# Seven-product block matmul layers, top-two routing and a short gated recurrence

A Trainium2 kernel in raw Bass, and a series of changes to it. Each change is traced through the code, then its result is given.

The kernel walks nine layers (`NN`) of seven block products with four tiles each, in the order of `TILES`. Every fp32 operand of these products is split into a rounded float32r part and a remainder on the scalar and vector engines, and the tensor engine adds three matmuls per operand pair into the five `main` PSUM banks. The scalar and vector engines evict those banks into SBUF, while DMAs load, save and reload blocks in nine shared places. `logits` fills `lgp` for the routing, `aggregate` sums routed rows into `acc`, and `last_product`, a Silu gate and the recurrence result `y8` form the first eight output rows. Raw semaphores order the engines and the DMAs: each engine keeps its own `Waits` record, and the `counts` tables give the value that belongs to many of the steps.

## The inputs

The reference program's inputs, by name, type and shape:

~~~text
L0_attn_u: float32 [4, 1024, 1024]
L0_attn_a: float32 [1024]
L0_attn_b: float32 [1024]
L0_attn_c: float32 [1024]
L0_attn_d: float32 [1024]
L0_attn_gate_w: float32 [1024, 1024]
L0_attn_gate_b: float32 [1024]
L0_attn_d_lr_u: float32 [1024, 4]
L0_attn_d_lr_v: float32 [4, 1024]
L0_ffn_w1: float32 [1024, 1024]
L0_ffn_w3: float32 [1024, 1024]
L0_ffn_w2: float32 [1024, 1024]
L0_ffn_wr: float32 [8, 1024]
~~~

## The kernel

This version passes the check below. Parts that the changes do not touch are left out, as marked.

~~~python
from contextlib import ExitStack
import concourse.bass as bass
from concourse import mybir
P = 128
D = 1024
KT = D // P
TOK = 4096
SEQ = 1024
UT = 1024
HT = 512
E = 8
RANK = 4
EPS = 1e-5
Q = 32
NQ = P // Q
QC = D // NQ
NU = 4
GATE = 4
L2 = 5
NN = L2 + NU
BATCH = (1, 2, 0, 3)
RAW = 2
SOURCE = {L2: 2, L2 + 1: 3, L2 + 2: 0, L2 + 3: 1}
FOLDED = tuple(n for n in SOURCE if SOURCE[n] < RAW)
JOBS = [(u, r) for u in (2, 3, 0, 1) for r in range(KT)] + [("wr", 0)]
JOBS += [("w1", r) for r in range(KT)]
PLACES = 9
BANKS = 5
# ... lines 29 to 31 left out
ALU = mybir.AluOpType
ACT = mybir.ActivationFunctionType
AX = mybir.AxisListType
CA, CB, CC, CD, CG, CU, CV, CW, CN = 0, 8, 16, 24, 32, 40, 72, 104, 360
CHAINS = ((0, 1), (2,), (3, 4), (5, 6))
CHAINS0 = ((0, 1), (3,), (2,), (4,), (5, 6))
OUT_OF = {1: (0, 0), 4: (1, 0), 5: (1, 1), 6: (0, 1)}
AT_OF = {v: k for k, v in OUT_OF.items()}
BLK = {"a": (0, 0), "c": (1, 0), "b": (0, 1), "d": (1, 1)}
LO_PLACE = ("l0", "l1", "f", "b", "c", "a", "d")
X_FROM = ("a", "c", "f", "b", "c", "a", "d")
PLACE = (
# ... lines 44 to 57 left out
    dict(a=(0, 45), c=(4, 45), h0=(2, 46), l0=(6, 46), b=(8, 47), d=(1, 47), h1=(5, 48), l1=(3, 48), f=(7, ("p", 6)),
         p=(2, 49), h2=(6, 49), h3=(5, 50), h4=(3, 50), h5=(6, 51), h6=(7, 51)),
    dict(a=(5, 52), c=(8, 52), h0=(3, 53), l0=(4, 53), b=(6, 54), d=(0, 54), h1=(7, 55), l1=(1, 55), f=(2, ("p", 7)),
         p=(3, 56), h2=(4, 56), h3=(7, 57), h4=(1, 57), h5=(4, 58), h6=(2, 58)),
)
TAIL, TAIL_AFTER = 7, 59
ROW_OF = tuple(Q * q + (0 if q % 2 else Q - E) for q in range(NQ))
class Waits:
    def __init__(self, eng):
        self.eng = eng
        self.seen = {}
    def wait_ge(self, sem, value):
        if value > self.seen.get(id(sem), 0):
            self.seen[id(sem)] = value
            self.eng.wait_ge(sem, value)
def counts(*names):
    return {name: k + 1 for k, name in enumerate(names)}
# ... lines 75 to 82 left out
def chains(n):
    return CHAINS if n else CHAINS0
def order(n):
    return [i for c in chains(n) for i in c]
def rank(n, i):
    return 7 * n + order(n).index(i)
def layer_of(n):
    return 0 if n < GATE else 1 if n == GATE else 2
TILES = [(n, p, j) for n in range(NN) for p in range(7) for j in range(4)]
# ... lines 92 to 94 left out
HI = counts(*((0, i) for i in (2, 4, 5, 6)), *((n, i) for n in range(1, NN) for i in range(7)))
LO = HI
TS = counts(*((0, k) for k in (2, 4, 1)), *((n, k) for n in range(1, NN) for k in (1, 2, 4, 3)))
SS = counts(*((0, k) for k in (1, 2, 4)), *((w, k) for w in (1, 2) for k in (1, 3, 2, 4)))
WH = counts(*((0, p) for p in (4, 2, 5, 6)), *((1, p) for p in range(5)), (2, 0), (1, 5), (2, 1), (1, 6),
            *((2, p) for p in range(2, 7)))
WO = counts(*((0, p) for p in (2, 4, 5, 6)), *((w, p) for w in (1, 2) for p in range(7)))
LN = counts(*((n, b) for n in range(RAW, GATE) for b in "acbd"))
LQ = counts(*((n, b) for n in range(GATE) for b in "acbd"))
FOLD = counts(*((n, b) for n in FOLDED for b in "acbd"))
PH = counts(*((n, i) for n in range(L2, NN - 1) for i in (1, 4, 5, 6)), *((NN - 1, i) for i in (4, 5, 1, 6)))
GX = counts(*((i, j) for i in OUT_OF for j in range(4)))
MV = counts(*(2 * u + h for u in (2, 3, 0, 1) for h in range(2)))
BACK = (counts(*range(RAW, GATE)), counts(*range(RAW, GATE), *((n, h) for n in FOLDED for h in range(2))))
PIECES = {"a": 4, "c": 2}
PART = counts(*((b, k) for b in "ac" for k in range(PIECES[b])))
HALVES = (slice(0, 2), slice(2, 4))
def program(nc, x, xT, xa, wB, w11, w1, wr, w2T, small, out):
# ... lines 113 to 130 left out
    xh_d = nc.dram_tensor("xh_d", (2, 2, P, 4, HT), F32).ap()
    H_d = nc.dram_tensor("H_d", (NU, 2, 2, P, 4, HT), F32).ap()
    sw_d = nc.dram_tensor("sw_d", (E, 1), F32).ap()
    mv_d = nc.dram_tensor("mv_d", (2 * NU, 2, HT), F32).ap()
    with ExitStack() as ctx:
        def sb(name, shape, dt=F32):
            return ctx.enter_context(nc.sbuf_tensor(name, shape, dt))
        def ps(name, shape):
            return ctx.enter_context(nc.psum_tensor(name, shape, F32))
        def sem(name):
            return ctx.enter_context(nc.semaphore(name))
        def both(name):
            with nc.sbuf_tensor(name + "f", [P, 4, HT], F32) as f:
                pass
            return f, sb(name + "r", [P, 4, HT], F32R)
        with nc.sbuf_tensor("w2f", [P, KT, D], F32) as w2f:
            pass
        W = [(both(f"wh{p}"), both(f"wl{p}")) for p in range(7)]
        X = []
        for q in range(PLACES):
            if q == TAIL:
                with nc.sbuf_tensor("tail", [P, 4, HT], F32) as tail:
# ... lines 153 to 155 left out
        u3 = sb("u3", [P, 4, HT])
        rows = sb("rows", [P, 2, D])
        bcs = [sb(f"bc{h}", [P, 2, HT]) for h in range(2)]
        cst = sb("cst", [P, CN])
        L = sb("L", [P, TOK // P, E])
        lg = sb("lg", [P, KT * Q])
        mhalf = sb("mhalf", [P, 4])
        iota = sb("iota", [P, E])
        mvu = sb("mvu", [P, 2 * NU, Q])
        nm = sb("nm", [P, 1])
        acs = sb("acs", [P, 2 * NU, 2, 4])
        ws = sb("ws", [P, KT])
        wrs = sb("wrs", [P, 1])
# ... lines 169 to 178 left out
        mvs = sb("mvs", [P, Q])
        def w_f(p, part):
            return W[p][part][0][:, :, :]
        def w_r(p, part):
            return W[p][part][1][:, :, :]
        def w_from(w, p):
            return {0: w_f(2, 1), 1: w_f(6, 1), 2: w_f(6, 0)}.get(p, w_f(p, 1)) if w == 0 else w_f(p, 1)
        def piece(buf, c0, m, n):
            return buf[:, c0:c0 + m * n].rearrange("p (m n) -> p m n", n=n)
# ... lines 188 to 195 left out
        dl, th = routes[:, 896:928], routes[:, 928:960]
        tag = routes[:, 960:992]
        Gt, Gi, pr = piece(st0, 128, KT, E), piece(st0, 192, KT, E), piece(st0, 256, KT, RANK)
        xt = rows[:, :, :].rearrange("p a n -> p (a n)").rearrange("p (t n) -> p t n", n=HT)
        wr32 = cst[:, CW:CW + KT * Q].rearrange("p (k e) -> p k e", e=Q)
        tb = tail[:, :, :].rearrange("p a n -> p (a n)")
        o32 = [tb[:, c + Q:c + 5 * Q] for c in (0, 5 * Q)]
        y8, x8, fin = tb[:, 512:768], tb[:, 768:1024], tb[:, 1024:1280]
        gate8 = u3[:, 0, 0:QC]
        yt = lg[:, 0:KT * Q].rearrange("p (k e) -> p k e", e=Q)
        main = [ps(f"main{i}", [P, HT]) for i in range(BANKS)]
        lgp = [ps(f"lgp{i}", [P, HT]) for i in range(2)]
        spare = ps("spare", [P, HT])
        acc = [lgp[1], spare]
        s_row = [sem(f"s_row{i}") for i in range(2)]
        s_pl = [sem(f"s_pl{i}") for i in range(PLACES)]
        s_wl = [sem(f"s_wl{i}") for i in range(7)]
        s_cst = sem("s_cst")
        s_po = sem("s_po")
        s_pz = sem("s_pz")
        s_xs = [sem(f"s_xs{b}") for b in "acbd"]
        s_ln = sem("s_ln")
        s_dv = sem("s_dv")
        s_hi = sem("s_hi")
        s_lo = sem("s_lo")
        s_t = sem("s_t")
        s_x0 = {b: [sem(f"s_x0{b}{k}") for k in range(PIECES[b])] for b in "ac"}
        s_w0 = {b: [sem(f"s_w0{b}{k}") for k in range(PIECES[b])] for b in "ac"}
        s_xh0 = sem("s_xh0")
        s_xo0 = sem("s_xo0")
        s_wh0 = sem("s_wh0")
        s_wo0 = sem("s_wo0")
        s_wc = sem("s_wc")
        s_td = sem("s_td")
        s_hq = sem("s_hq")
        s_lz = sem("s_lz")
# ... lines 232 to 274 left out
        s_fm = sem("s_fm")
        s_fe = sem("s_fe")
        s_fin = sem("s_fin")
        s_cp = sem("s_cp")
        s_out = sem("s_out")
        rows8 = [slice(Q * q, Q * q + E) for q in range(NQ)]
        last8 = [slice(r, r + E) for r in ROW_OF]
        def job_buf(q):
            return rows[:, q % 2, :]
        def job_loaded(on, q):
            on.wait_ge(s_row[q % 2], 16 * (q // 2 + 1))
        def job_done(on, q):
            on.wait_ge(s_st2, q + 1)
        def part(v, b, k):
            m = 4 // PIECES[b]
            return v[:, k * m:(k + 1) * m, :]
        def xf(n, name):
            return X[PLACE[n][name][0]][0][:, :, :]
        def xr(n, name):
            return X[PLACE[n][name][0]][1][:, :, :]
        def in_group(v, q):
            return v.rearrange("p (j q i) -> p q j i", q=NQ, i=Q)[:, q, :, :]
        def done(g):
            return 4 * (g + 1)
        def vacated(on, n, name):
# ... lines 300 to 306 left out
            elif was == "T1":
                on.wait_ge(s_t, TS[(0, 1)])
                on.wait_ge(s_lq, LQ[(0, "b")])
            elif isinstance(was, tuple):
                for j in range(4):
# ... lines 312 to 314 left out
        def raw_in(on, n, b):
            if n == 0 and b in "ac":
                for s in s_x0[b]:
                    on.wait_ge(s, 16)
            elif RAW <= n < GATE:
                on.wait_ge(s_ln, LN[(n, b)])
            elif n in FOLDED:
                on.wait_ge(s_fs, FOLD[(n, b)])
            else:
                loaded_in(on, n, b)
        def loaded_in(on, n, b):
            q, v = loads[(n, b)]
            on.wait_ge(s_pl[q], v)
        def x_in(on, n, i):
            on.wait_ge(s_lo, LO[(n, i)])
        def w_in(on, w, i):
            if w == 0 and i < 2:
                b = "ac"[i]
                on.wait_ge(s_wo0, PART[(b, PIECES[b] - 1)])
            elif w == 0 and i == 3:
                on.wait_ge(s_wz, 2)
            else:
                on.wait_ge(s_wo, WO[(w, i)])
        def part_in(on, b, k):
            on.wait_ge(s_xo0, PART[(b, k)])
            on.wait_ge(s_wo0, PART[(b, k)])
        def mm(n, i, j):
            return 4 * rank(n, i) + j + 1
        def pv(n, i, j):
            return 20 * n + 4 * (i - 2) + j + 1
# ... lines 345 to 348 left out
        def c_buf(n, i, j):
            if i == 1 and n >= L2:
                return xf(n, "p")[:, j, :]
            if i in (1, 5):
                return u3[:, j, :]
            if i == 6:
                return s1[:, j, :]
            return xf(n, "o")[:, j, :] if n < L2 else xt[:, j, :]
# ... lines 357 to 391 left out
        turned_at = {(0, 6, 0): 4, (1, 1, 1): 5, (2, 1, 3): 6, (2, 5, 1): 7, (3, 1, 3): 0, (3, 2, 3): 1, (3, 3, 3): 2,
                     (3, 5, 1): 3}
        back_at = {(0, 6, 1): (2, 0), (1, 1, 2): (2, 1), (2, 2, 0): (3, 0), (2, 5, 2): (3, 1)}
        save_at = {(1, 4, 3): "a", (1, 5, 2): "c", (2, 0, 1): "b", (2, 1, 0): "d"}
        ending = [bank[(NN - 1, 6, j)] for j in range(4)]
        FB = [b for b in range(BANKS) if b not in ending][0]
        fb_user = {}
        for t, b in bank.items():
            fb_user[b] = t
        block = ctx.enter_context(nc.Block())
        @block.sync
        def _(eng):
            on = Waits(eng)
# ... lines 405 to 419 left out
            def sums_back():
                on.wait_ge(s_sws, 16)
                eng.dma_start(sw[:, :], sw_d.rearrange("e o -> (o e)").partition_broadcast(P)).then_inc(s_swl, 16)
            def first_block(b, k):
                src = xa[k] if b == "a" else part(xT[BATCH[0], 1, 0], b, k)
                eng.dma_start(part(xf(0, b), b, k), src).then_inc(s_x0[b][k], 16)
            def first_weights(b, k):
                src = w11[k] if b == "a" else part(wB[0, 0, 1], b, k)
                eng.dma_start(part(w_from(0, "ac".index(b)), b, k), src).then_inc(s_w0[b][k], 16)
            def weights(w, p, o, k):
                if w:
                    on.wait_ge(s_mm, done(7 * ((GATE, L2)[w - 1] - 1) + p))
                eng.dma_start(w_f(p, 1), wB[w, o - 1, k - 1]).then_inc(s_wl[p], 16)
            def load(n, b):
# ... lines 434 to 440 left out
                else:
# ... lines 442 to 444 left out
                    src = H_d[u, kh, h]
                eng.dma_start(xf(n, b), src).then_inc(s_pl[loads[(n, b)][0]], 16)
            def save(b):
                raw_in(on, RAW, b)
# ... lines 449 to 490 left out
            for t in range(4, len(TILES)):
# ... lines 492 to 551 left out
                if (n, p, j) in save_at:
                    save(save_at[(n, p, j)])
                if n == NN - 1:
                    if at == (3, 0):
                        on.wait_ge(s_oz, 1)
                        for q in range(NQ):
                            eng.dma_start(x8[last8[q], :], x[0:E, q * QC:(q + 1) * QC]).then_inc(s_x8, 16)
                    if at == (3, 1):
                        on.wait_ge(s_mm, done(7 * (NN - 1) + 1))
                        for r in range(2):
                            eng.dma_start(w2f[:, 4 * r:4 * r + 4, :],
                                          w2T.rearrange("(k p) n -> p k n", p=P)[:, 4 * r:4 * r + 4, :]).then_inc(s_w2, 16)
                    if at == (3, 2):
                        on.wait_ge(s_oz, 1)
                        on.wait_ge(s_yt, 1)
                        for q in range(NQ):
                            for g in range(NQ):
                                eng.dma_start(y8[last8[q], :].rearrange("e (k c) -> e k c", c=P)[:, :, Q * g:Q * (g + 1)],
                                              yt[rows8[g], 2 * q:2 * q + 2, :]).then_inc(s_ye, 16)
            on.wait_ge(s_fin, 1)
            eng.dma_start(out[0:E, 0:2 * QC].rearrange("e (q c) -> q e c", c=QC),
                          fin[ROW_OF[0]:ROW_OF[0] + 2 * E, :]).then_inc(s_out, 16)
            on.wait_ge(s_cp, 16 * (TOK // P))
            on.wait_ge(s_out, 16 * 2)
        @block.gpsimd
        def _(eng):
            on = Waits(eng)
            eng.memset(mhalf[:, :], -0.5).then_inc(s_po, 1)
            eng.iota(iota[:, :], pattern=[[-1, E]], base=E, channel_multiplier=0,
                     allow_small_or_imprecise_dtypes=True).then_inc(s_po, 1)
            eng.memset(mvu[:, :, 8:Q], 0.0).then_inc(s_po, 1)
            count = [3]
            def link(ins):
                count[0] += 1
                ins.then_inc(s_po, 1)
                on.wait_ge(s_po, count[0])
            def deviations(s):
                job_done(on, 4 * MV[s] - 1)
                eng.tensor_scalar(mvu[:, s, 0:4], acs[:, s, 0, :], 1.0 / D, None, ALU.mult)
                link(eng.tensor_scalar(mvu[:, s, 4:8], acs[:, s, 1, :], 1.0 / D, EPS, ALU.mult, ALU.add))
                eng.tensor_tensor(mvu[:, s, 4:8], mvu[:, s, 4:8], mhalf[:, :], ALU.pow).then_inc(s_mv, 1)
            for s in MV:
                deviations(s)
            on.wait_ge(s_ln, LN[(GATE - 1, "d")])
            eng.memset(Pz, 0.0).then_inc(s_pz, 1)
            eng.memset(y[:, :, E:Q], 0.0).then_inc(s_y, 1)
            on.wait_ge(s_mm, done(TAIL_AFTER))
            eng.memset(tb[:, 0:D + QC], 0.0).then_inc(s_oz, 1)
        @block.scalar
        def _(eng):
            on = Waits(eng)
            count = [0]
            def link(ins):
                count[0] += 1
                ins.then_inc(s_ac, 1)
                on.wait_ge(s_ac, count[0])
            on.wait_ge(s_po, 1)
            eng.activation(nm[:, :], mhalf[:, 0:1], ACT.Silu)
            def row_sums(q):
                job_loaded(on, q)
                of, r = JOBS[q]
                buf = job_buf(q)
                if of == "w1":
                    eng.activation(buf, buf, ACT.Copy, accum_out=ws[:, r:r + 1]).then_inc(s_st2, 1)
                    return
                if of == "wr":
                    eng.activation(buf[0:E, :], buf[0:E, :], ACT.Copy, accum_out=wrs[0:E, :]).then_inc(s_st2, 1)
                    return
                total, square = (acs[:, 2 * of + r // 4, e, r % 4:r % 4 + 1] for e in range(2))
                link(eng.activation(buf, buf, ACT.Copy, accum_out=total))
                link(eng.activation(nm[:, :], total, ACT.Copy, scale=-1.0 / D))
                eng.activation(buf, buf, ACT.Square, bias=nm[:, 0:1], accum_out=square).then_inc(s_st2, 1)
            def first_block(b, k):
                on.wait_ge(s_x0[b][k], 16)
                eng.activation(part(xr(0, "h" + "01"[b == "c"]), b, k), part(xf(0, b), b, k), ACT.Copy).then_inc(s_xh0, 1)
            def first_weights(b, k):
                p = "ac".index(b)
                on.wait_ge(s_w0[b][k], 16)
                if (b, k) == ("a", 0):
                    eng.activation(w_r(0, 0)[:, 0, 0:2 * P], w_from(0, 0)[:, 0, 0:2 * P], ACT.Copy).then_inc(s_wc, 1)
                    eng.activation(w_r(0, 0)[:, 0, 2 * P:HT], w_from(0, 0)[:, 0, 2 * P:HT], ACT.Copy).then_inc(s_wh0, 1)
                    return
                eng.activation(part(w_r(p, 0), b, k), part(w_from(0, p), b, k), ACT.Copy).then_inc(s_wh0, 1)
            def high3(e):
                vacated(on, 0, "h3")
# ... lines 637 to 646 left out
            def high(n, i):
# ... lines 648 to 650 left out
                else:
                    on.wait_ge(s_t, TS[(n, {2: 2, 3: 3, 4: 4, 5: 1}[i])])
                eng.activation(xr(n, f"h{i}"), xf(n, x_from(n, i)), ACT.Copy).then_inc(s_hi, 1)
            def weights(w, p):
                if p in (0, 1, 4):
# ... lines 656 to 661 left out
            def evict(n, i, j):
                bk = main[bank[(n, i, j)]][:, :]
                if i == 0:
                    on.wait_ge(s_mm, mm(n, i, j))
                    if n:
                        c_gone(on, n - 1, 6, j)
                    eng.activation(s1[:, j, :], bk, ACT.Copy).then_inc(s_pa, 1)
                elif (n, i) == (0, 3):
                    on.wait_ge(s_mm, mm(n, i, j))
                    c_gone(on, 0, 1, j)
                    eng.activation(u3[:, j, :], bk, ACT.Copy).then_inc(s_p3, 1)
                elif i == 1:
                    on.wait_ge(s_mm, mm(n, i, j))
                    if n >= L2:
                        vacated(on, n, "p")
                    elif n:
                        c_gone(on, n - 1, 5, j)
                    if n == GATE:
                        on.wait_ge(s_hb, 1)
                        eng.activation(c_buf(n, i, j), bk, ACT.Tanh, bias=hb[:, j:j + 1], scale=0.5).then_inc(s_pa, 1)
                    elif n < RAW:
                        eng.activation(c_buf(n, i, j), bk, ACT.Copy).then_inc(s_pa, 1)
                    else:
                        eng.activation(c_buf(n, i, j), bk, ACT.Silu).then_inc(s_pa, 1)
                elif i in OUT_OF and n >= RAW:
                    on.wait_ge(s_pv, pv(n, i, j))
                    c, o = c_buf(n, i, j), OUT_OF[i][0]
                    if n == GATE:
                        on.wait_ge(s_hb, 1)
                        eng.activation(c, c, ACT.Tanh, bias=hb[:, 4 * o + j:4 * o + j + 1], scale=0.5).then_inc(s_sl, 1)
                    else:
                        eng.activation(c, c, ACT.Silu).then_inc(s_sl, 1)
            def store(n, i, j):
                if n < GATE and i in OUT_OF:
                    c_ready(on, n, i, j)
                    o, h = OUT_OF[i]
                    eng.dma_start(H_d[n, o, h, :, j, :], c_buf(n, i, j)).then_inc(
                        s_ss[j] if i == 6 else s_sg[j] if i == 4 else s_su[j], 16)
            for k in range(PIECES["a"]):
                first_block("a", k)
                first_weights("a", k)
            first_block("c", 0)
            first_weights("c", 0)
            first_block("c", 1)
            for j in range(4):
                evict(0, 0, j)
# ... lines 708 to 712 left out
            for t in range(4, len(TILES)):
# ... lines 714 to 749 left out
                if at == (0, 0) and n == GATE:
                    on.wait_ge(s_cst, 16)
                    eng.activation(hb[:, :], cst[:, CG:CG + KT], ACT.Copy, scale=0.5).then_inc(s_hb, 1)
                    eng.activation(aa[:, :], cst[:, CA:CA + KT], ACT.Tanh).then_inc(s_hb, 1)
                if at == (1, 0) and n == GATE:
                    on.wait_ge(s_dl, 1)
# ... lines 756 to 788 left out
                        weights(n - 3, 5)
                    if at == (4, 0):
                        weights(n - 3, 6)
                if (n, p, j) in job_at:
                    row_sums(job_at[(n, p, j)])
            evict(NN - 1, 6, 3)
            on.wait_ge(s_fm, 1)
            eng.activation(gate8, main[FB][:, 0:QC], ACT.Silu).then_inc(s_fe, 1)
            on.wait_ge(s_fin, 1)
            eng.dma_start(out[0:E, 2 * QC:4 * QC].rearrange("e (q c) -> q e c", c=QC),
                          fin[ROW_OF[2]:ROW_OF[2] + 2 * E, :]).then_inc(s_out, 16)
        @block.tensor
        def _(eng):
            on = Waits(eng)
            def three(o, sh, sl_, mh, ml, first, last):
                eng.matmul(o, sh, mh, start=first, stop=False, skip_group_check=True)
                eng.matmul(o, sh, ml, start=False, stop=False, skip_group_check=True)
                return eng.matmul(o, sl_, mh, start=False, stop=last, skip_group_check=True)
            def warm(idle, times):
                on.wait_ge(s_one, 1)
                for q in range(times):
                    eng.matmul(idle[:, q % 4 * P:(q % 4 + 1) * P], ones, ones, start=True, stop=True)
            def first_product(k):
                xh, xl = xr(0, "h0"), xr(0, "l0")
                wh, wl = w_r(0, 0), w_r(0, 1)
                out_of = [main[bank[(0, 0, j)]][:, :] for j in range(4)]
                js = [slice(j * P, (j + 1) * P) for j in range(4)]
                if k == 0:
                    on.wait_ge(s_xh0, PART[("a", 0)])
                    for j in range(4):
                        if j < 2:
                            on.wait_ge(s_wc, 1)
                        else:
                            on.wait_ge(s_wh0, PART[("a", 0)])
                        eng.matmul(out_of[j], wh[:, k, js[j]], xh[:, k, :], start=True, stop=False, skip_group_check=True)
                    on.wait_ge(s_xo0, PART[("a", 0)])
                    for j in range(4):
                        eng.matmul(out_of[j], wh[:, k, js[j]], xl[:, k, :], start=False, stop=False, skip_group_check=True)
                    on.wait_ge(s_wo0, PART[("a", 0)])
                    for j in range(4):
                        eng.matmul(out_of[j], wl[:, k, js[j]], xh[:, k, :], start=False, stop=False, skip_group_check=True)
                    return
                part_in(on, "a", k)
                for j in range(4):
                    ins = three(out_of[j], wh[:, k, js[j]], wl[:, k, js[j]], xh[:, k, :], xl[:, k, :], False, False)
                    if k == 3:
                        ins.then_inc(s_mm, 1)
            def second_product(k):
                xh, xl = xr(0, "h1"), xr(0, "l1")
                wh, wl = w_r(1, 0), w_r(1, 1)
                part_in(on, "c", k * PIECES["c"] // 4)
                for j in range(4):
                    bank_free(on, 0, 1, j)
                    js = slice(j * P, (j + 1) * P)
                    ins = three(main[bank[(0, 1, j)]][:, :], wh[:, k, js], wl[:, k, js], xh[:, k, :], xl[:, k, :],
                                False, k == 3)
                    if k == 3:
                        ins.then_inc(s_mm, 1)
            def product(n, i, j):
                w = layer_of(n)
# ... lines 849 to 857 left out
                for k in range(4):
# ... lines 859 to 864 left out
                    else:
                        ins = three(o, xh[:, k, js], xl[:, k, js], wh[:, k, :], wl[:, k, :], first, last)
                ins.then_inc(s_mm, 1)
            def logits(n, b):
                kh, h = BLK[b]
                on.wait_ge(s_cst, 16)
                raw_in(on, n, b)
                if n and kh == 0:
                    on.wait_ge(s_rt, 2 * n + h - 1)
                for k in range(4):
                    for q in range(NQ):
                        ins = eng.matmul(lgp[h][Q * q:Q * (q + 1), 0:P].rearrange("p (j i) -> p j i", i=Q),
                                         wr32[:, 4 * kh + k, :], in_group(xf(n, b)[:, k, :], q),
                                         start=(kh == 0 and k == 0), stop=(kh == 1 and k == 3))
                ins.then_inc(s_lq, 1)
            def aggregate(n, i, of):
                o, h = OUT_OF[i]
                on.wait_ge(s_pz, 2)
                on.wait_ge(s_rt, 2 * NU)
                u = SOURCE[n]
                for j in of:
                    c_ready(on, n, i, j)
                    for q in range(NQ):
                        ins = eng.matmul(acc[o][Q * q:Q * (q + 1), 0:P].rearrange("p (k i) -> p k i", i=Q),
                                         Pz[:, 8 * u + 4 * h + j, :], in_group(c_buf(n, i, j), q),
                                         start=(n == L2 and h == 0 and j == 0), stop=(n == NN - 1 and h == 1 and j == 3))
                return ins
            def last_product(o):
                on.wait_ge(s_w2, 32)
                on.wait_ge(s_ft, 2 - o)
                on.wait_ge(s_pv, pv(*fb_user[FB]))
                for k in range(4 * o, 4 * o + 4):
                    for q in range(NQ):
                        c = Q * (k + 1 + k // 4) - (ROW_OF[q] - Q * q)
                        ins = eng.matmul(main[FB][Q * q:Q * (q + 1), 0:QC], tb[:, c:c + Q], w2f[:, k, q * QC:(q + 1) * QC],
                                         start=(k == 4), stop=(k == 3))
                return ins
            warm(spare, 16)
            for k in range(4):
                first_product(k)
            for k in range(4):
                second_product(k)
            for t in range(7, len(TILES)):
                n, p, j = TILES[t]
# ... lines 909 to 912 left out
                    if at == (1, 3):
                        for b in "acbd":
                            logits(0, b)
                if n in (1, 2, 3) and at == (0, 3):
                    for b in "acbd":
                        logits(n, b)
                if n == L2 and at == (3, 2):
                    on.wait_ge(s_um, 1)
                    on.wait_ge(s_one, 1)
                    on.wait_ge(s_rt, 2 * NU)
                    eng.matmul(lgp[0][:, 0:RANK], ones, prs[:, :], start=True, stop=True).then_inc(s_at, 1)
                if n > L2 and at == (0, 1):
                    for i in (1, 4, 5, 6):
                        aggregate(n - 1, i, range(4)).then_inc(s_ph, 1)
            for i in (4, 5, 1, 6):
                aggregate(NN - 1, i, range(4)).then_inc(s_ph, 1)
            last_product(1)
            last_product(0).then_inc(s_fm, 1)
        @block.vector
        def _(eng):
            on = Waits(eng)
            count = [0]
            def link(ins):
                count[0] += 1
                ins.then_inc(s_dv, 1)
                on.wait_ge(s_dv, count[0])
            def tt(o, a, b, op):
                return eng.tensor_tensor(o, a, b, op)
            def stats_turned(s):
                on.wait_ge(s_mv, MV[s])
                on.wait_ge(s_po, 3)
                if MV[s] > 1:
                    on.wait_ge(s_mvd, 16 * NQ * (MV[s] - 1))
                eng.transpose(mvs[:, :], mvu[:, s, :]).then_inc(s_mvs, 1)
            def first_block(b, k):
                on.wait_ge(s_xh0, PART[(b, k)])
                h = "01"[b == "c"]
                tt(part(xr(0, "l" + h), b, k), part(xf(0, b), b, k), part(xr(0, "h" + h), b, k).bitcast(F32),
                   ALU.subtract).then_inc(s_xo0, 1)
            def first_weights(b, k):
                on.wait_ge(s_wh0, PART[(b, k)])
                if (b, k) == ("a", 0):
                    on.wait_ge(s_wc, 1)
                p = "ac".index(b)
                tt(part(w_r(p, 1), b, k), part(w_from(0, p), b, k), part(w_r(p, 0), b, k).bitcast(F32),
                   ALU.subtract).then_inc(s_wo0, 1)
            def difference(e):
                for b in "bd":
                    raw_in(on, 0, b)
                of = HALVES[e]
                tt(xf(0, "f")[:, of, :], xf(0, "d")[:, of, :], xf(0, "b")[:, of, :], ALU.subtract).then_inc(s_td, 1)
            def low3(e):
                on.wait_ge(s_hq, e + 1)
                vacated(on, 0, "l3")
                of = HALVES[e]
                tt(xr(0, "l3")[:, of, :], xf(0, "f")[:, of, :], xr(0, "h3")[:, of, :].bitcast(F32),
                   ALU.subtract).then_inc(s_lz, 1)
            def weights_difference(e):
                for s in s_w0["a"]:
                    on.wait_ge(s, 16)
                on.wait_ge(s_wl[5], wloads[(0, 5)])
                of = HALVES[e]
                tt(w_f(3, 1)[:, of, :], w_f(2, 1)[:, of, :], w_f(5, 1)[:, of, :], ALU.subtract).then_inc(s_sd, 1)
            def low_weights3(e):
                on.wait_ge(s_wq, e + 1)
                of = HALVES[e]
                tt(w_r(3, 1)[:, of, :], w_f(3, 1)[:, of, :], w_r(3, 0)[:, of, :].bitcast(F32), ALU.subtract).then_inc(s_wz, 1)
            def normalize(n, b):
                h = BLK[b][1]
# ... lines 982 to 984 left out
                link(tt(xf(n, b), xf(n, b), mean, ALU.subtract))
                tt(xf(n, b), xf(n, b), rstd, ALU.mult).then_inc(s_ln, 1)
            def fold(n, b):
                kh, h = BLK[b]
# ... lines 989 to 996 left out
                link(ins)
                tt(v, v, rstd, ALU.mult).then_inc(s_fd, 1)
            def low(n, i):
                on.wait_ge(s_hi, HI[(n, i)])
# ... lines 1001 to 1109 left out
            def evict(n, i, j):
                if i < 2 or (n, i) == (0, 3):
                    return
                bk = main[bank[(n, i, j)]][:, :]
                on.wait_ge(s_mm, mm(n, i, j))
                old = s1[:, j, :]
                dst = old
                if i == 2:
                    on.wait_ge(s_pa, pa(n, 0, j))
                elif i == 3:
                    on.wait_ge(s_pv, pv(n, 2, j))
                    if n < L2:
                        c_gone(on, n, 1, j)
                    else:
                        c_gone(on, n - 1, 5, j)
                    dst = u3[:, j, :]
                elif i == 4:
                    if n < L2:
                        vacated(on, n, "o")
                    elif n == L2:
                        on.wait_ge(s_gx, 16)
                    else:
                        c_gone(on, n - 1, 4, j)
                    dst = c_buf(n, 4, j)
                    if n == 0:
                        on.wait_ge(s_pv, pv(0, 3, j))
                        old = u3[:, j, :]
                elif i == 5:
                    old = u3[:, j, :]
                    dst = old
                    on.wait_ge(s_pv, pv(n, 3, j))
                tt(dst, old, bk, ALU.add).then_inc(s_pv, 1)
            def upper(j):
                on.wait_ge(s_p3, j + 1)
                on.wait_ge(s_pv, pv(0, 2, j))
                tt(u3[:, j, :], u3[:, j, :], s1[:, j, :], ALU.add).then_inc(s_pv, 1)
            def gated(i, j):
                k = GX[(i, j)] - 1
# ... lines 1148 to 1155 left out
                if h == 0 and j == 3:
                    link(ins)
                    ins = eng.tensor_scalar(ug8[:, 4 * o:4 * o + 4, :], first8, 0.5, None, ALU.mult)
                ins.then_inc(s_gx, 1)
            def logits_turned(c):
                on.wait_ge(s_lq, 2 * (c + 1))
                on.wait_ge(s_rt, c)
                flat = lg[:, 0:P]
                link(eng.transpose(flat, lgp[c % 2][:, 0:P]))
                eng.tensor_copy(L[:, 4 * c:4 * c + 4, :], flat.rearrange("p (j e) -> p j e", e=Q)[:, :, 0:E]).then_inc(s_rt, 1)
            def logits_normalized():
                on.wait_ge(s_rt, 2 * NU)
                on.wait_ge(s_swl, 16)
                on.wait_ge(s_mv, len(MV))
                for s in range(2 * RAW):
                    of = L[:, 4 * s:4 * s + 4, :]
                    mean, rstd = (mvu[:, s, 4 * e:4 * e + 4].unsqueeze(2).to_broadcast([P, 4, E]) for e in range(2))
                    part_ = piece(lg[:, 0:P], 32 * s, 4, E)
                    link(tt(part_, mean, sw[:, :].unsqueeze(1).to_broadcast([P, 4, E]), ALU.mult))
                    link(tt(of, of, part_, ALU.subtract))
                    link(tt(of, of, rstd, ALU.mult))
            def each(v):
                return v.unsqueeze(2).to_broadcast([P, TOK // P, E])
            def two_greatest():
                on.wait_ge(s_rt, 2 * NU)
                on.wait_ge(s_ln, LN[(GATE - 1, "d")])
                number = iota[:, :].unsqueeze(1).to_broadcast([P, TOK // P, E])
                of = L[:, :, :]
                for r in range(2):
# ... lines 1185 to 1189 left out
                    if r == 0:
                        link(eng.scalar_tensor_tensor(rest, chosen[0], -3.0e38, of, ALU.mult, ALU.add))
                        of = rest
                tt(dl, top[:, 0, :], top[:, 1, :], ALU.subtract).then_inc(s_dl, 1)
            def shares():
                on.wait_ge(s_th, 1)
# ... lines 1196 to 1199 left out
                link(tt(chosen[1], chosen[1], each(g12[:, 1, :]), ALU.mult))
                tt(Pz[:, :, 0:E], chosen[0], chosen[1], ALU.add).then_inc(s_pz, 1)
            def mean_of_gated():
                on.wait_ge(s_cst, 16)
                on.wait_ge(s_gx, 16)
                link(tt(um[:, :], us[:, 0, :], us[:, 1, :], ALU.add))
                link(eng.tensor_scalar(um[:, :], um[:, :], 0.5 / SEQ, None, ALU.mult))
                du = cst[:, CU:CU + KT * RANK].rearrange("p (k r) -> p k r", r=RANK)
                link(tt(pr[:, :, :], du, um[:, :].unsqueeze(2).to_broadcast([P, KT, RANK]), ALU.mult))
                eng.tensor_reduce(prs[:, :], pr[:, :, :].rearrange("p k r -> p r k"), AX.X, ALU.add).then_inc(s_um, 1)
            def attention():
                on.wait_ge(s_at, 1)
                link(eng.tensor_copy(rr[:, :], lgp[0][:, 0:RANK]))
                dv = cst[:, CV:CV + KT * RANK].rearrange("p (k r) -> p k r", r=RANK)
                link(tt(pr[:, :, :], dv, rr[:, :].unsqueeze(1).to_broadcast([P, KT, RANK]), ALU.mult))
                link(eng.tensor_reduce(de[:, :], pr[:, :, :], AX.X, ALU.add))
                link(eng.scalar_tensor_tensor(de[:, :], de[:, :], 1.0 / max(1.0, float(RANK)), cst[:, CD:CD + KT],
                                              ALU.mult, ALU.add))
                on.wait_ge(s_hb, 2)
                link(eng.tensor_copy(Gt[:, :, 0], aa[:, :]))
                for t in range(1, E):
                    link(tt(Gt[:, :, t], Gt[:, :, t - 1], aa[:, :], ALU.mult))
                link(eng.tensor_copy(Gi[:, :, :], Gt[:, :, :]))
                link(eng.tensor_scalar(Gi[:, :, 0], Gt[:, :, 0], 1e-6, None, ALU.max))
                link(eng.reciprocal(Gi[:, :, :], Gi[:, :, :]))
                def col(c0):
                    return cst[:, c0:c0 + KT].unsqueeze(2).to_broadcast([P, KT, E])
                y8s = y[:, :, 0:E]
                link(tt(y8s, ug8[:, :, :], col(CB), ALU.mult))
                link(tt(y8s, y8s, Gi[:, :, :], ALU.mult))
                for t in range(1, E):
                    link(tt(y[:, :, t], y[:, :, t], y[:, :, t - 1], ALU.add))
                link(tt(y8s, y8s, Gt[:, :, :], ALU.mult))
                link(tt(y8s, y8s, col(CC), ALU.mult))
                link(tt(ug8[:, :, :], ug8[:, :, :], de[:, :].unsqueeze(2).to_broadcast([P, KT, E]), ALU.mult))
                link(tt(y8s, y8s, ug8[:, :, :], ALU.add))
                on.wait_ge(s_y, 1)
                eng.transpose(yt[:, :, :].rearrange("p k e -> p (k e)"), y[:, :, :].rearrange("p k e -> p (k e)")).then_inc(s_yt, 1)
            def aggregate_turned(o):
                on.wait_ge(s_ph, PH[(NN - 1, 5 if o else 6)])
                on.wait_ge(s_oz, 1)
                eng.transpose(o32[o], acc[o][:, 0:P]).then_inc(s_ft, 1)
            eng.memset(ones, 1.0).then_inc(s_one, 1)
            for k in range(PIECES["a"]):
                first_block("a", k)
                first_weights("a", k)
            first_block("c", 0)
            first_weights("c", 0)
            first_block("c", 1)
            weights_difference(0)
# ... lines 1250 to 1257 left out
            for t in range(4, len(TILES)):
# ... lines 1259 to 1379 left out
                        two_greatest()
                    if at == (2, 1):
                        shares()
                if n == L2:
                    if at == (1, 2):
                        mean_of_gated()
                    if at == (5, 2):
                        attention()
            evict(NN - 1, 6, 3)
            aggregate_turned(1)
            aggregate_turned(0)
            on.wait_ge(s_x8, 16 * NQ)
            on.wait_ge(s_fe, 1)
            on.wait_ge(s_ye, 16 * NQ * NQ)
            link(tt(fin, gate8, y8, ALU.mult))
            tt(fin, fin, x8, ALU.add).then_inc(s_fin, 1)
def kernel(**inputs):
    import numpy as np
    import concourse.bacc as bacc
    from concourse.bass_utils import run_bass_kernel_spmd
    nc = bacc.Bacc("TRN2", target_bir_lowering=False, num_devices=1, dynamic_dma_scratch_size=256)
    t = {k: np.asarray(v) for k, v in inputs.items()}
    def rows(v):
        return np.ascontiguousarray(v.reshape(KT, P, -1).transpose(1, 0, 2).reshape(P, -1))
    def blocks(w):
        return w.reshape(2, HT, 2, 4, P).transpose(0, 2, 4, 3, 1)
    small = np.concatenate(
        [rows(t["L0_attn_" + n]) for n in ("a", "b", "c", "d", "gate_b", "d_lr_u")]
        + [rows(t["L0_attn_d_lr_v"].T), rows(np.pad(t["L0_ffn_wr"].T, ((0, 0), (0, Q - E))))], axis=1)
    arrays = {
        "x": np.ascontiguousarray(t["L0_attn_u"].reshape(TOK, D)),
        "xT": np.ascontiguousarray(t["L0_attn_u"].reshape(NU, 2, HT, 2, 4, P).transpose(0, 3, 1, 5, 4, 2)),
        "xa": np.ascontiguousarray(t["L0_attn_u"][BATCH[0], :HT, :HT].T.reshape(4, P, HT)),
        "wB": np.ascontiguousarray(np.stack([blocks(t[n]) for n in ("L0_ffn_w1", "L0_attn_gate_w", "L0_ffn_w3")])),
        "w11": np.ascontiguousarray(t["L0_ffn_w1"][:HT, :HT].T.reshape(4, P, HT)),
        "w1": np.ascontiguousarray(t["L0_ffn_w1"]),
        "wr": np.ascontiguousarray(t["L0_ffn_wr"]),
        "w2T": np.ascontiguousarray(t["L0_ffn_w2"].T),
        "small": np.ascontiguousarray(small),
    }
    args = [nc.dram_tensor(n, a.shape, mybir.dt.from_np(a.dtype), kind="ExternalInput").ap() for n, a in arrays.items()]
    out = nc.dram_tensor("out", (TOK, D), F32, kind="ExternalOutput").ap()
    program(nc, *args, out)
    r = run_bass_kernel_spmd(nc, [arrays], core_ids=[0])
    return r.results[0]["out"].reshape(t["L0_attn_u"].shape)
~~~

## The check

Each version is built for the chip and then run in the instruction-level simulator with its race detector on. The run must end, and the outputs must be finite and agree with the reference within bounds. A version can fail by a data race (a PSUM bank conflict among them), a semaphore race, a deadlock, NaN or inf, wrong values, a read of memory that it has not written, or a refusal by the build. The simulator fills memory that was never written with NaN and refuses most reads of bytes that still belong to an earlier tile.

## Change 1, to the kernel above

~~~diff
--- before.py
+++ after.py
@@ -222,6 +222,7 @@
         s_x0 = {b: [sem(f"s_x0{b}{k}") for k in range(PIECES[b])] for b in "ac"}
         s_w0 = {b: [sem(f"s_w0{b}{k}") for k in range(PIECES[b])] for b in "ac"}
         s_xh0 = sem("s_xh0")
+        s_xd = sem("s_xd")
         s_xo0 = sem("s_xo0")
         s_wh0 = sem("s_wh0")
         s_wo0 = sem("s_wo0")
@@ -698,7 +699,8 @@
                     eng.dma_start(H_d[n, o, h, :, j, :], c_buf(n, i, j)).then_inc(
                         s_ss[j] if i == 6 else s_sg[j] if i == 4 else s_su[j], 16)
             for k in range(PIECES["a"]):
-                first_block("a", k)
+                if k:
+                    first_block("a", k)
                 first_weights("a", k)
             first_block("c", 0)
             first_weights("c", 0)
@@ -814,7 +816,7 @@
                 out_of = [main[bank[(0, 0, j)]][:, :] for j in range(4)]
                 js = [slice(j * P, (j + 1) * P) for j in range(4)]
                 if k == 0:
-                    on.wait_ge(s_xh0, PART[("a", 0)])
+                    on.wait_ge(s_xd, 1)
                     for j in range(4):
                         if j < 2:
                             on.wait_ge(s_wc, 1)
@@ -899,7 +901,7 @@
                         ins = eng.matmul(main[FB][Q * q:Q * (q + 1), 0:QC], tb[:, c:c + Q], w2f[:, k, q * QC:(q + 1) * QC],
                                          start=(k == 4), stop=(k == 3))
                 return ins
-            warm(spare, 16)
+            warm(spare, 18)
             for k in range(4):
                 first_product(k)
             for k in range(4):
@@ -945,7 +947,10 @@
                     on.wait_ge(s_mvd, 16 * NQ * (MV[s] - 1))
                 eng.transpose(mvs[:, :], mvu[:, s, :]).then_inc(s_mvs, 1)
             def first_block(b, k):
-                on.wait_ge(s_xh0, PART[(b, k)])
+                if (b, k) == ("a", 0):
+                    on.wait_ge(s_xd, 1)
+                else:
+                    on.wait_ge(s_xh0, PART[(b, k)] - 1)
                 h = "01"[b == "c"]
                 tt(part(xr(0, "l" + h), b, k), part(xf(0, b), b, k), part(xr(0, "h" + h), b, k).bitcast(F32),
                    ALU.subtract).then_inc(s_xo0, 1)
@@ -1240,6 +1245,8 @@
                 on.wait_ge(s_oz, 1)
                 eng.transpose(o32[o], acc[o][:, 0:P]).then_inc(s_ft, 1)
             eng.memset(ones, 1.0).then_inc(s_one, 1)
+            on.wait_ge(s_x0["a"][0], 16)
+            eng.tensor_copy(part(xr(0, "h0"), "a", 0), part(xf(0, "a"), "a", 0)).then_inc(s_xd, 1)
             for k in range(PIECES["a"]):
                 first_block("a", k)
                 first_weights("a", k)
~~~

The change moves the rounding of the first piece of block "a" into h0 from the scalar engine to the vector engine, signals it on the new `s_xd`, and lengthens `warm` to 18. Two things are to be checked: whether each remaining wait on `s_xh0` counts exactly the pieces the scalar engine still writes, and whether `s_xd` orders every reader of h0's first piece after the vector copy.

`PART` numbers a0 to a3 as 1 to 4, and c0 and c1 as 5 and 6. Under `if k:` the scalar engine rounds a1, a2, a3, c0 and c1 in that order, so `s_xh0` receives five increments, and the piece numbered v is increment v - 1. The vector engine's `first_block` waits for `PART[(b, k)] - 1`, which is 1 to 5 for these pieces; a0 takes the other branch. One engine posts them from a FIFO queue, so each value names one piece.

The a0 copy waits for the full 16 of `s_x0["a"][0]` and posts `s_xd`. The subtraction for a0 on the same engine waits `s_xd` >= 1; the Trainium skill's VectorE page says the drain after an op does not make a same-engine read after a write safe, and that a semaphore does. The tensor engine waits `s_xd` >= 1 before all twelve matmuls at `k == 0`, eight of which read `xh[:, 0, :]`.

For k = 1 to 3, `part_in` waits `s_xo0` >= k + 1, posted by a subtraction that had itself waited for the rounded piece.

Verdict: it passes the check.

Result: the version passed the check.

## Change 2, to the kernel above

~~~diff
--- before.py
+++ after.py
@@ -199,7 +199,7 @@
         xt = rows[:, :, :].rearrange("p a n -> p (a n)").rearrange("p (t n) -> p t n", n=HT)
         wr32 = cst[:, CW:CW + KT * Q].rearrange("p (k e) -> p k e", e=Q)
         tb = tail[:, :, :].rearrange("p a n -> p (a n)")
-        o32 = [tb[:, c + Q:c + 5 * Q] for c in (0, 5 * Q)]
+        o32 = tb[:, Q:Q + KT * Q].rearrange("p (k e) -> p k e", e=Q)
         y8, x8, fin = tb[:, 512:768], tb[:, 768:1024], tb[:, 1024:1280]
         gate8 = u3[:, 0, 0:QC]
         yt = lg[:, 0:KT * Q].rearrange("p (k e) -> p k e", e=Q)
@@ -698,7 +698,8 @@
                     eng.dma_start(H_d[n, o, h, :, j, :], c_buf(n, i, j)).then_inc(
                         s_ss[j] if i == 6 else s_sg[j] if i == 4 else s_su[j], 16)
             for k in range(PIECES["a"]):
-                first_block("a", k)
+                if k:
+                    first_block("a", k)
                 first_weights("a", k)
             first_block("c", 0)
             first_weights("c", 0)
@@ -895,11 +896,11 @@
                 on.wait_ge(s_pv, pv(*fb_user[FB]))
                 for k in range(4 * o, 4 * o + 4):
                     for q in range(NQ):
-                        c = Q * (k + 1 + k // 4) - (ROW_OF[q] - Q * q)
+                        c = Q * (k + 1) - (ROW_OF[q] - Q * q)
                         ins = eng.matmul(main[FB][Q * q:Q * (q + 1), 0:QC], tb[:, c:c + Q], w2f[:, k, q * QC:(q + 1) * QC],
                                          start=(k == 4), stop=(k == 3))
                 return ins
-            warm(spare, 16)
+            warm(spare, 18)
             for k in range(4):
                 first_product(k)
             for k in range(4):
@@ -1238,8 +1239,10 @@
             def aggregate_turned(o):
                 on.wait_ge(s_ph, PH[(NN - 1, 5 if o else 6)])
                 on.wait_ge(s_oz, 1)
-                eng.transpose(o32[o], acc[o][:, 0:P]).then_inc(s_ft, 1)
+                eng.transpose(o32[:, 4 * o:4 * o + 4, :].rearrange("p k e -> p (k e)"), acc[o][:, 0:P]).then_inc(s_ft, 1)
             eng.memset(ones, 1.0).then_inc(s_one, 1)
+            on.wait_ge(s_x0["a"][0], 16)
+            eng.tensor_copy(part(xr(0, "h0"), "a", 0), part(xf(0, "a"), "a", 0)).then_inc(s_xh0, 1)
             for k in range(PIECES["a"]):
                 first_block("a", k)
                 first_weights("a", k)
~~~

The change packs both halves of `o32` without the gap between them, and moves the first rounding into h0 to the vector engine, still signalled on `s_xh0`. Two things are to be checked: whether each `s_xh0` value identifies the piece its waiter needs with two engines incrementing it, and whether every `tb` column that `last_product(1)` reads is settled when `s_ft` reaches 1.

Two engines now post `s_xh0`. The vector engine's `tensor_copy` of a0 waits only for `s_x0["a"][0]`. The scalar engine's first post is a1, behind `s_x0["a"][1]` and the rounding of weight piece a0; up to these posts neither engine waits for the other. If a1 finishes first, `s_xh0` is 1 while h0's first piece is still being written. Both waits for `PART[("a", 0)]`, the value 1, can pass then: the vector subtraction for a0 and `first_product(0)`. The subtraction's place behind the copy does not help, since the Trainium skill's VectorE page denies that queue order makes such a read safe. The value 1 names no piece, so the semaphore races, and a chip can read stale bytes.

`last_product(1)` waits `s_ft` >= 1. For k = 4 and even q, c is 160 - 24 = 136, so it reads columns 136 to 167, while `aggregate_turned(0)` may still be writing 32 to 159. This second fault stands at the kernel's end, so the first is met earlier. On a chip columns 136 to 159 feed only rows that are not stored.

Verdict: it fails with a semaphore race.

Result: the version failed with a semaphore race.

~~~text
SemaphoreRace: Activation (I-479) increments semaphore 142:s_xh0 from 1 to 2 and is not ordered after DVE (I-5401)'s wait for it >= 1, which can be met by DVE (I-5399) (incremented it to 1) and also by this update: on hardware the wait may pass after either.
~~~

## Change 3, on top of change 1

~~~diff
--- before.py
+++ after.py
@@ -396,6 +396,7 @@
         save_at = {(1, 4, 3): "a", (1, 5, 2): "c", (2, 0, 1): "b", (2, 1, 0): "d"}
         ending = [bank[(NN - 1, 6, j)] for j in range(4)]
         FB = [b for b in range(BANKS) if b not in ending][0]
+        made8 = [main[FB][:, 0:P], lgp[0][:, 0:P]]
         fb_user = {}
         for t, b in bank.items():
             fb_user[b] = t
@@ -569,7 +570,7 @@
                             for g in range(NQ):
                                 eng.dma_start(y8[last8[q], :].rearrange("e (k c) -> e k c", c=P)[:, :, Q * g:Q * (g + 1)],
                                               yt[rows8[g], 2 * q:2 * q + 2, :]).then_inc(s_ye, 16)
-            on.wait_ge(s_fin, 1)
+            on.wait_ge(s_fin, 2)
             eng.dma_start(out[0:E, 0:2 * QC].rearrange("e (q c) -> q e c", c=QC),
                           fin[ROW_OF[0]:ROW_OF[0] + 2 * E, :]).then_inc(s_out, 16)
             on.wait_ge(s_cp, 16 * (TOK // P))
@@ -794,9 +795,10 @@
                 if (n, p, j) in job_at:
                     row_sums(job_at[(n, p, j)])
             evict(NN - 1, 6, 3)
-            on.wait_ge(s_fm, 1)
-            eng.activation(gate8, main[FB][:, 0:QC], ACT.Silu).then_inc(s_fe, 1)
-            on.wait_ge(s_fin, 1)
+            for e in range(2):
+                on.wait_ge(s_fm, e + 1)
+                eng.activation(gate8[:, e * P:(e + 1) * P], made8[e], ACT.Silu).then_inc(s_fe, 1)
+            on.wait_ge(s_fin, 2)
             eng.dma_start(out[0:E, 2 * QC:4 * QC].rearrange("e (q c) -> q e c", c=QC),
                           fin[ROW_OF[2]:ROW_OF[2] + 2 * E, :]).then_inc(s_out, 16)
         @block.tensor
@@ -817,22 +819,20 @@
                 js = [slice(j * P, (j + 1) * P) for j in range(4)]
                 if k == 0:
                     on.wait_ge(s_xd, 1)
-                    for j in range(4):
-                        if j < 2:
-                            on.wait_ge(s_wc, 1)
-                        else:
-                            on.wait_ge(s_wh0, PART[("a", 0)])
-                        eng.matmul(out_of[j], wh[:, k, js[j]], xh[:, k, :], start=True, stop=False, skip_group_check=True)
-                    on.wait_ge(s_xo0, PART[("a", 0)])
-                    for j in range(4):
-                        eng.matmul(out_of[j], wh[:, k, js[j]], xl[:, k, :], start=False, stop=False, skip_group_check=True)
-                    on.wait_ge(s_wo0, PART[("a", 0)])
-                    for j in range(4):
-                        eng.matmul(out_of[j], wl[:, k, js[j]], xh[:, k, :], start=False, stop=False, skip_group_check=True)
-                    return
-                part_in(on, "a", k)
+                else:
+                    on.wait_ge(s_xh0, PART[("a", k)] - 1)
                 for j in range(4):
-                    ins = three(out_of[j], wh[:, k, js[j]], wl[:, k, js[j]], xh[:, k, :], xl[:, k, :], False, False)
+                    if k == 0 and j < 2:
+                        on.wait_ge(s_wc, 1)
+                    else:
+                        on.wait_ge(s_wh0, PART[("a", k)])
+                    eng.matmul(out_of[j], wh[:, k, js[j]], xh[:, k, :], start=(k == 0), stop=False, skip_group_check=True)
+                on.wait_ge(s_xo0, PART[("a", k)])
+                for j in range(4):
+                    eng.matmul(out_of[j], wh[:, k, js[j]], xl[:, k, :], start=False, stop=False, skip_group_check=True)
+                on.wait_ge(s_wo0, PART[("a", k)])
+                for j in range(4):
+                    ins = eng.matmul(out_of[j], wl[:, k, js[j]], xh[:, k, :], start=False, stop=False, skip_group_check=True)
                     if k == 3:
                         ins.then_inc(s_mm, 1)
             def second_product(k):
@@ -891,17 +891,18 @@
                                          Pz[:, 8 * u + 4 * h + j, :], in_group(c_buf(n, i, j), q),
                                          start=(n == L2 and h == 0 and j == 0), stop=(n == NN - 1 and h == 1 and j == 3))
                 return ins
-            def last_product(o):
+            def last_product(o, e):
                 on.wait_ge(s_w2, 32)
                 on.wait_ge(s_ft, 2 - o)
                 on.wait_ge(s_pv, pv(*fb_user[FB]))
+                on.wait_ge(s_yt, 1)
                 for k in range(4 * o, 4 * o + 4):
                     for q in range(NQ):
-                        c = Q * (k + 1 + k // 4) - (ROW_OF[q] - Q * q)
-                        ins = eng.matmul(main[FB][Q * q:Q * (q + 1), 0:QC], tb[:, c:c + Q], w2f[:, k, q * QC:(q + 1) * QC],
+                        c, r = Q * (k + 1 + k // 4) - (ROW_OF[q] - Q * q), q * QC + P * e
+                        ins = eng.matmul(made8[e][Q * q:Q * (q + 1), :], tb[:, c:c + Q], w2f[:, k, r:r + P],
                                          start=(k == 4), stop=(k == 3))
                 return ins
-            warm(spare, 18)
+            warm(spare, 8)
             for k in range(4):
                 first_product(k)
             for k in range(4):
@@ -928,8 +929,10 @@
                         aggregate(n - 1, i, range(4)).then_inc(s_ph, 1)
             for i in (4, 5, 1, 6):
                 aggregate(NN - 1, i, range(4)).then_inc(s_ph, 1)
-            last_product(1)
-            last_product(0).then_inc(s_fm, 1)
+            for e in range(2):
+                last_product(1, e)
+            for e in range(2):
+                last_product(0, e).then_inc(s_fm, 1)
         @block.vector
         def _(eng):
             on = Waits(eng)
@@ -1396,10 +1399,12 @@
             aggregate_turned(1)
             aggregate_turned(0)
             on.wait_ge(s_x8, 16 * NQ)
-            on.wait_ge(s_fe, 1)
             on.wait_ge(s_ye, 16 * NQ * NQ)
-            link(tt(fin, gate8, y8, ALU.mult))
-            tt(fin, fin, x8, ALU.add).then_inc(s_fin, 1)
+            for e in range(2):
+                of = slice(e * P, (e + 1) * P)
+                on.wait_ge(s_fe, e + 1)
+                link(tt(fin[:, of], gate8[:, of], y8[:, of], ALU.mult))
+                tt(fin[:, of], fin[:, of], x8[:, of], ALU.add).then_inc(s_fin, 1)
 def kernel(**inputs):
     import numpy as np
     import concourse.bacc as bacc
~~~

The change splits the last product, its gate and final sum into two column halves held in `main[FB]` and `lgp[0]`, regroups `first_product` by operand, and shortens `warm`. Two things are to be checked: whether the `s_yt` wait covers the last earlier use of `lgp[0]`, and whether the waits on `s_xh0`, `s_wh0`, `s_xo0` and `s_wo0` cover each operand of the regrouped matmuls.

The matmul into `lgp[0][:, 0:RANK]` waits `s_rt` >= 8, which follows all eight `logits_turned` reads. Its result is read by `attention`, whose first linked instruction copies it into `rr` and whose last, the transpose into `yt`, posts `s_yt`. So `s_yt` >= 1 puts that read before `last_product` writes the bank. The halves lie in two banks, each starting at k == 4 and stopping at k == 3 per quadrant. `s_fm`, `s_fe` and `s_fin` each count 1 and 2, and both final stores wait for 2.

In `first_product`, `s_xd` covers `xh` at k = 0. For later k, `s_xh0` >= k names piece a_k, because the scalar engine begins at a1. `s_wc` covers the columns of j = 0 and 1 at k = 0, and `s_wh0` >= k + 1 covers the other `wh` slices. `s_xo0` and `s_wo0` >= k + 1 cover `xl` and `wl`. Each bank starts once, at k == 0, and its last matmul, the `wl` one at k == 3, posts `s_mm` as 1 to 4, which `mm(0, 0, j)` expects.

Verdict: it passes the check.

Result: the version passed the check.
